# Graph transformer layer: linear attention, gated feed-forward, edge-masked attention, routed experts

A Trainium2 kernel in raw Bass, and a series of changes to it. Each change is traced through the code, then its result is given.

The kernel streams weights as numbered quarters through a ring of slots. A DMA fills `raw`, the scalar engine writes a rounded copy to `wsp[:, 0, slot, :]` and raises `w_hi`, and the vector engine writes the remainder to `wsp[:, 1, slot, :]` and raises `w_lo`. The tensor engine takes each quarter with `open_quarter()`, runs the three products in `PASSES` into PSUM, and raises `w_started` at a quarter's first matmul, which tells the scalar engine how far the ring may be refilled. Linear attention, a gated feed-forward, 16 masked attention heads taken in pairs and 10 expert slots follow one another, with rows scattered and gathered through `xs_dram` and `ys_dram`. Every engine runs its own stream, and a `Tally` keeps a running count from which waits take their values, inside and outside the hardware loops made by `repeat`.

## The inputs

The reference program's inputs, by name, type and shape:

~~~text
x: float32 [384, 1024]
src: int32 [6144]
dst: int32 [6144]
edge_type_5: int32 [6144]
L0_gnn_edge_type_weights: float32 [4]
L0_gnn_wq: float32 [1024, 1024]
L0_gnn_bq: float32 [1024]
L0_gnn_wk: float32 [1024, 1024]
L0_gnn_bk: float32 [1024]
L0_gnn_wv: float32 [1024, 1024]
L0_gnn_bv: float32 [1024]
L0_gnn_wiq: float32 [1024, 1024]
L0_gnn_biq: float32 [1024]
L0_gnn_wik: float32 [1024, 1024]
L0_gnn_bik: float32 [1024]
L0_gnn_wiv: float32 [1024, 1024]
L0_gnn_biv: float32 [1024]
L0_gnn_wo: float32 [1024, 1024]
L0_gnn_bo: float32 [1024]
L0_mix_Wqkv: float32 [1024, 3072]
L0_mix_bqkv: float32 [3072]
L0_mix_Wg: float32 [1024, 341]
L0_mix_bg: float32 [341]
L0_mix_Wu: float32 [1024, 341]
L0_mix_bu: float32 [341]
L0_mix_Wd: float32 [341, 1024]
L0_mix_bd: float32 [1024]
L0_mix_g1: float32 [1024]
L0_mix_b1: float32 [1024]
L0_mix_g2: float32 [1024]
L0_mix_b2: float32 [1024]
L0_ffn_switch_w: float32 [1024, 8]
L0_ffn_switch_b: float32 [8]
L0_ffn_w1: float32 [8, 1024, 512]
L0_ffn_b1: float32 [8, 512]
L0_ffn_w2: float32 [8, 512, 1024]
L0_ffn_b2: float32 [8, 1024]
~~~

## The kernel

This version passes the check below. Parts that the changes do not touch are left out, as marked.

~~~python
from contextlib import ExitStack, contextmanager
import concourse.bass as bass
from concourse import mybir
ALU = mybir.AluOpType
ACT = mybir.ActivationFunctionType
F32 = mybir.dt.float32
F32R = mybir.dt.float32r
I32 = mybir.dt.int32
AX_X = mybir.AxisListType.X
P = 128
N = 384
NT = N // P
D = 1024
KT = D // P
HEADS = 16
PAIRS = HEADS // 2
DH = D // HEADS
E_EDGES = 6144
EC = E_EDGES // P
GROUP = 3
PIECES = EC // GROUP
FH = 341
FHT = 3
EXPERTS = 8
F = 512
SLOTS = (N - EXPERTS) // P + EXPERTS
RING = 4
HALF = 512
NONE = -1.0e30
PASSES = ((0, 0), (0, 1), (1, 0))
B_MQ, B_MK, B_Q, B_K, B_V, B_IQ, B_IK, B_IV, B_G, B_U = 0, 8, 16, 24, 32, 40, 48, 56, 64, 67
NBIAS = 70
C_ID, C_TRI, C_ONE, C_W8, C_SLOT, C_EXP = 0, 128, 256, 384, 392, 392 + SLOTS * EXPERTS
C_SPARE = C_EXP + 1
NCONST = C_SPARE + EC
R_LOGIT, R_MAX, R_NMAX, R_EXP, R_SUM, R_PROB, R_HOT, R_FIRST, R_RANK, R_TOTAL, R_POS = range(11)
Q_MQ, Q_MK, Q_MV, Q_GQ, Q_GK, Q_GV, Q_GU = 0, 8, 16, 24, 32, 40, 48
Q_DOWN = Q_GU + 2 * FHT
Q_PAIR = Q_DOWN + 3
Q_WO = Q_PAIR + 3 * PAIRS
Q_MOE = Q_WO + 8
QE = 8
class Tally:
    def __init__(self, n=0):
        self.n, self.i, self.per = n, None, 0
    @property
    def value(self):
        return self.n if self.i is None else self.i * self.per + self.n
    def add(self, n=1):
        self.n += n
        return self.value
@contextmanager
def repeat(engine, times, per):
    first = {t: t.n for t in per}
    with engine.Fori(0, times) as i:
        for t, n in per.items():
            t.i, t.per = i, n
        yield i
    for t, n in per.items():
        assert t.n == first[t] + n, (t.n, first[t], n)
        t.n, t.i = first[t] + n * times, None
def slot_of(q):
    if q < Q_PAIR:
        return q % RING
    if q < Q_WO:
        return 1 + (q - Q_PAIR) % 3
    return (q - Q_WO) % RING
def graph_layer(nc, x, rowb, cols, consts, later, src_rows, dst_rows, src_cols, dst_cols, type_cols,
                type_weights, w_stream, w_experts, switch_w, b12, out):
    with ExitStack() as ctx:
        def sb(name, shape, dt=F32):
            return ctx.enter_context(nc.sbuf_tensor(name, shape, dt))
        def sem(name):
            return ctx.enter_context(nc.semaphore(name))
# ... lines 75 to 86 left out
        vt = sb("vt", [P, N])
        diag = sb("diag", [P, P])
        rowbuf = sb("rowbuf", [P, 2, D])
        bias = sb("bias", [P, NBIAS])
        cst = sb("cst", [P, NCONST])
        swt = sb("swt", [P, KT, EXPERTS])
        sbias = sb("sbias", [P, NT * EXPERTS])
        ones_r = sb("ones_r", [P, 2], F32R)
        slot_hot = sb("slot_hot", [P, P], F32R)
        ei = sb("ei", [P, 3, EC], I32)
        ef = sb("ef", [P, 6, EC])
        eidx = sb("eidx", [P, EC], I32)
        tw = sb("tw", [P, 4, 4])
        dup = sb("dup", [P, EC])
        stats = sb("stats", [P, NT, 2, 6])
        mv = sb("mv", [P, NT, 2])
        rs = sb("rs", [P, NT, 2])
        half = sb("half", [P, 1])
        waited = sb("waited", [P, 1])
        den = sb("den", [P, 2 * NT])
        smx = sb("smx", [P, 2, NT])
        snm = sb("snm", [P, 2, NT])
        ssum = sb("ssum", [P, 2, NT])
        sinv = sb("sinv", [P, 2, NT])
        rt = sb("rt", [P, 11, NT * EXPERTS])
        cum = sb("cum", [P, 4, 12])
        slotc = sb("slotc", [P, SLOTS, EXPERTS])
        slote = sb("slote", [P, 3, SLOTS])
        posi = sb("posi", [P, NT], I32)
        rowi = sb("rowi", [P, SLOTS], I32)
        ident = cst[:, C_ID:C_ID + P]
        tri = cst[:, C_TRI:C_TRI + P]
        ones = cst[:, C_ONE:C_ONE + P]
        maskflat = maskb[:].rearrange("p t n -> p (t n)")
        probs = work[:].rearrange("p (s t n) -> p s t n", s=2, t=NT)
        edge_rows = [rowbuf[:].rearrange("p a b -> p (a b)")[:, 768 * n:768 * (n + 1)].bitcast(I32)
                     .rearrange("p (a b) -> p a b", a=2) for n in range(2)]
# ... lines 124 to 130 left out
        ps = ctx.enter_context(nc.psum_tensor("ps", [P, 8, HALF], F32))
        table = nc.dram_tensor("edge_table", [N * N + P * EC, 1], F32).ap()
        xs_dram = nc.dram_tensor("slot_x", [SLOTS * P, D], F32).ap()
        ys_dram = nc.dram_tensor("slot_y", [SLOTS * P, D], F32).ap()
# ... lines 135 to 151 left out
        hid_hi, hid_lo = sem("hid_hi"), sem("hid_lo")
        down_ready, down_sum, mix_done = sem("down_ready"), sem("down_sum"), sem("mix_done")
        s_ready, s_max, s_exp, s_norm = sem("s_ready"), sem("s_max"), sem("s_exp"), sem("s_norm")
        pt_ready, pt_hi, pt_lo = sem("pt_ready"), sem("pt_hi"), sem("pt_lo")
# ... lines 156 to 178 left out
        def set_banks(t):
            return ps[:, 2 + 2 * t:4 + 2 * t, :].rearrange("p a (b c) -> p (a b) c", c=P)
        def whole(a):
            return ps[:, a:a + 2, :].rearrange("p a b -> p (a b)")
# ... lines 183 to 188 left out
            def load(row, slot, split):
                if split is not None:
                    sp.wait_ge(w_lo, split)
                sp.dma_start(raw[:, slot, :], w_stream[bass.ds(row, P), :]).then_inc(raw_in[slot], 16)
            def load_piece(first, buf, read):
                for k, r in enumerate((src_rows, dst_rows)):
                    if read is not None:
                        sp.wait_ge(piece_done, read)
                    sp.dma_start(edge_rows[buf][:, k, :],
                                 r[bass.ds(first, N)].partition_broadcast(P)).then_inc(piece_in[buf], 16)
# ... lines 199 to 222 left out
            def expert_rows(s, first):
                r = sp.value_load(rowi[0:1, bass.ds(s, 1)], min_val=0, max_val=(EXPERTS - 1) * QE * P)
                return [sp.snap(r + (first + j) * P) for j in range(4)]
            def load_expert(row, j, split):
                sp.wait_ge(w_lo, split)
                sp.dma_start(raw[:, j, :], w_experts[bass.ds(row, P), :]).then_inc(raw_in[j], 16)
# ... lines 229 to 242 left out
        def _(pool):
            step, rows_in = Tally(), Tally()
            R_BV, R_G1, R_B1, R_BD, R_G2, R_B2, R_BO, R_SW = range(8)
            def then(ins):
                ins.then_inc(pool_step, 1)
                pool.wait_ge(pool_step, step.add())
            def load_row(k, buf):
                pool.dma_start(rowbuf[:, buf, :], rowb[k].partition_broadcast(P)).then_inc(rowb_in, 16)
                rows_in.add(16)
# ... lines 252 to 257 left out
            def rstd(t, n):
                pool.wait_ge(stats_done, n + 1)
                then(nc.gpsimd.tensor_scalar(rs[:, t, 0:1], mv[:, t, 1:2], 1e-5, None, ALU.add))
                nc.gpsimd.tensor_tensor(rs[:, t, 1:2], rs[:, t, 0:1], half[:], ALU.pow).then_inc(rstd_done, 1)
# ... lines 262 to 307 left out
            for s in range(SLOTS):
                pool.dma_start(xs_dram[s * P:(s + 1) * P, :], rowbuf[:, 0, :]).then_inc(zero_out, 16)
            pool.wait_ge(zero_out, 16 * SLOTS)
            load_row(R_G2, 0)
            load_row(R_B2, 1)
# ... lines 313 to 331 left out
            for t in range(NT):
                rstd(t, 3 * NT + t)
            pool.wait_ge(zero_out, 16 * SLOTS)
            pool.wait_ge(pos_done, 1)
            for t in range(NT):
                pool.wait_ge(x2_done, t + 1)
                src = rowbuf[:, t, :] if t < 2 else work[:, 0:D]
                pool.indirect_dma_start(
                    out=xs_dram, out_offset=bass.IndirectOffsetOnAxis(ap=posi[:, t:t + 1], axis=0),
                    in_=src, in_offset=None).then_inc(xs_out, 16)
            pool.wait_ge(y_out, 16 * SLOTS)
            for t in range(NT):
                dst = rowbuf[:, t, :] if t < 2 else work[:, 0:D]
# ... lines 345 to 348 left out
        def _(act):
# ... lines 350 to 353 left out
            def prep(slot):
                act.wait_ge(raw_in[slot], used[slot].add(16))
                if q_no.i is not None or q_no.n >= RING:
                    act.wait_ge(w_started, q_no.value - 1)
                nc.scalar.activation(wsp[:, 0, slot, :], raw[:, slot, :], ACT.Copy).then_inc(w_hi, 1)
                q_no.add()
            def acc_part(dst, rows, b):
                bank = acc.n % 2
                act.wait_ge(acc_ready, acc.add())
                nc.scalar.activation(dst, ps[rows, bank, 0:N], ACT.Identity, bias=b).then_inc(acc_hi, 1)
# ... lines 364 to 374 left out
            def elu_step(m, j):
                bank = acc.n % 2
                if acc.i is not None or acc.n:
                    act.wait_ge(acc_free, acc.value)
                act.wait_ge(acc_ready, acc.add())
                b = bias[:, bass.ds(m + B_MQ, 1)]
                nc.scalar.activation(elu_e, ps[:, bank, 0:N], ACT.Exp, bias=b).then_inc(elu_parts, 1)
                nc.scalar.activation(elu_r, ps[:, bank, 0:N], ACT.Relu, bias=b).then_inc(elu_parts, 1)
                prep((j + 2) % RING)
                act.wait_ge(acc_free, acc.value)
                return acc.n
            def elu_hi_part(big, m):
                nc.scalar.activation(feat[big][:, 0, bass.ds(m, 1), :], elu_s, ACT.Copy).then_inc(elu_hi, 1)
            for j in range(RING):
                elu_step(j, j)
                elu_hi_part(1, j)
            with repeat(act, 1, turn) as i:
                for j in range(RING):
                    elu_step(i * RING + (RING + j), j)
                    elu_hi_part(1, i * RING + (RING + j))
            with repeat(act, 2, turn) as i:
                for j in range(RING):
                    elu_step(i * RING + (2 * RING + j), j)
# ... lines 398 to 409 left out
            for n, b0 in enumerate((B_Q, B_K, B_V)):
                with repeat(act, 2, turn) as i:
                    for j in range(RING):
                        m = i * RING + j
                        acc_part(feat[1 + n][:, 0, bass.ds(m, 1), :], everyone, bias[:, bass.ds(m + b0, 1)])
                        prep((j + 2) % RING)
            for t in range(NT):
                act.wait_ge(tr_ready, NT + t + 1)
                nc.scalar.activation(feat[0][:, 0, :, t * P:(t + 1) * P], set_banks(t), ACT.Copy).then_inc(tr_hi, 1)
            for m in range(FHT):
                bank = acc.n % 2
                act.wait_ge(acc_free, acc.value)
                act.wait_ge(acc_ready, acc.add())
                nc.scalar.activation(gate, ps[:, bank, 0:N], ACT.Silu, bias=bias[:, B_G + m:B_G + m + 1])\
                    .then_inc(acc_free, 1)
                prep(slot_of(q_no.n))
                act.wait_ge(acc_free, acc.add())
                nc.scalar.activation(pt[:, 0, m, :], hid, ACT.Copy).then_inc(hid_hi, 1)
                prep(slot_of(q_no.n))
            prep(slot_of(q_no.n))
            prep(slot_of(q_no.n))
            act.wait_ge(down_ready, NT)
            prep(slot_of(q_no.n))
            exp_no, pt_no = Tally(), Tally()
            def exps(s):
                act.wait_ge(s_max, exp_no.add())
                for t in range(NT):
                    nc.scalar.activation(probs[:, s, t, :], probs[:, s, t, :], ACT.Exp,
                                         bias=snm[:, s, t:t + 1], scale=DH ** -0.5,
                                         accum_out=ssum[:, s, t:t + 1]).then_inc(s_exp, 1)
            def pt_part(s):
                act.wait_ge(pt_ready, pt_no.add())
                nc.scalar.activation(pt[:, 0, :, :], ps[:, 2 + 3 * s:5 + 3 * s, 0:N], ACT.Copy).then_inc(pt_hi, 1)
            def head_rows(s):
                return slice(s * DH, (s + 1) * DH)
            def pair(p, first, last):
                if not first:
                    exps(0)
                    exps(1)
                acc_part(qp[:, 0, :], everyone, bias[:, bass.ds(p + B_IQ, 1)])
                prep(3)
                if not first:
                    pt_part(0)
                acc_part(kp[:, 0, :], everyone, bias[:, bass.ds(p + B_IK, 1)])
                prep(0 if last else 1)
                if not first:
                    acc_part(feat[0][head_rows(0), 0, bass.ds(p - 1, 1), :], head_rows(0), 0.0)
                    pt_part(1)
                acc.add()
                prep(1 if last else 2)
                if not first:
                    acc_part(feat[0][head_rows(1), 0, bass.ds(p - 1, 1), :], head_rows(1), 0.0)
                bank = acc.n % 2
                act.wait_ge(acc_ready, acc.add())
                nc.scalar.activation(vp[:, 0, :, :], ps[:, bank, 0:N].rearrange("p (t d) -> p t d", t=NT),
                                     ACT.Copy).then_inc(acc_hi, 1)
            pair(0, True, False)
            with repeat(act, PAIRS - 2, {q_no: 3, acc: 6, exp_no: 2, pt_no: 2,
                                         used[1]: 16, used[2]: 16, used[3]: 16}) as i:
                pair(i + 1, False, False)
            pair(PAIRS - 1, False, True)
            exps(0)
            exps(1)
# ... lines 473 to 475 left out
            for q in range(Q_WO + 2, Q_MOE):
                prep(slot_of(q))
            act.wait_ge(b12_in, 16)
            nc.scalar.activation(bigs[3][0:EXPERTS, 0, 0:F + D], work[0:EXPERTS, 0:F + D], ACT.Copy)\
# ... lines 480 to 492 left out
            nc.scalar.activation(pt[0:EXPERTS, 0, 0, :], ps[0:EXPERTS, 1, 0:N], ACT.Copy).then_inc(hott_copied, 1)
            xt, h_no, y_no, ht = Tally(2 * NT), Tally(), Tally(), Tally()
            act.wait_ge(xs_out, 16 * NT)
            act.dma_start(rowbuf[:, 0, :], xs_dram[0:P, :]).then_inc(xs_in, 16)
            def split_slot():
                act.wait_ge(tr_ready, xt.add())
                nc.scalar.activation(bigs[1][:, 0, 0:D], whole(2), ACT.Copy).then_inc(tr_hi, 1)
            def prep_x(slot):
                act.wait_ge(raw_in[slot], used[slot].add(16))
                act.wait_ge(w_started, q_no.value - 2)
                nc.scalar.activation(wsp[:, 0, slot, :], raw[:, slot, :], ACT.Copy).then_inc(w_hi, 1)
                q_no.add()
            def gelu():
                act.wait_ge(h_ready, h_no.add())
                nc.scalar.activation(h_buf, ps[:, 0, :], ACT.Gelu_apprx_tanh).then_inc(h_act, 1)
            def split_hidden():
                act.wait_ge(ht_ready, ht.add())
                nc.scalar.activation(bigs[2][:, 0, 0:F], ps[:, 1, :], ACT.Copy).then_inc(ht_hi, 1)
            def first_half_of_y(i):
                act.wait_ge(y_ready, y_no.add())
                act.wait_ge(y_out, i * 16)
                nc.scalar.activation(y_buf[:, 0:HALF], ps[:, 4, :], ACT.Copy).then_inc(y_half0, 1)
            def store_y(i):
                row = act.snap(i * P)
                act.wait_ge(y_half0, y_no.value)
                act.wait_ge(y_half1, y_no.value)
                act.dma_start(ys_dram[bass.ds(row, P), :], y_buf).then_inc(y_out, 16)
            prep_x(0)
            prep_x(1)
            split_slot()
            act.dma_start(rowbuf[:, 0, :], xs_dram[P:2 * P, :]).then_inc(xs_in, 16)
            for j in (2, 3, 0, 1):
                prep_x(j)
            gelu()
            split_slot()
            split_hidden()
            def slot_turn(i, last):
                if not last:
                    row = act.snap(i * P + 2 * P)
                    act.dma_start(rowbuf[:, 0, :], xs_dram[bass.ds(row, P), :]).then_inc(xs_in, 16)
                for j in (2, 3, 0, 1):
                    prep_x(j)
                gelu()
                if not last:
                    split_slot()
                for j in (2, 3, 0, 1):
                    prep_x(j)
                first_half_of_y(i)
                split_hidden()
                store_y(i)
            with repeat(act, SLOTS - 2, {q_no: QE, xt: 1, h_no: 1, y_no: 1, ht: 1,
                                         **{u: 32 for u in used}}) as i:
                slot_turn(i, False)
            slot_turn(SLOTS - 2, True)
            prep_x(2)
            prep_x(3)
            first_half_of_y(SLOTS - 1)
            store_y(SLOTS - 1)
        @block.vector
        def _(dve):
            q_no, step = Tally(), Tally()
            acc, hi_no = Tally(), Tally()
            everyone = slice(0, P)
            def then(ins):
                ins.then_inc(dve_step, 1)
                dve.wait_ge(dve_step, step.add())
            def lo(dst, value, hi):
                return nc.vector.tensor_tensor(dst, value, hi.bitcast(F32), ALU.subtract)
            def prep(slot):
                dve.wait_ge(w_hi, q_no.add())
                lo(wsp[:, 1, slot, :], raw[:, slot, :], wsp[:, 0, slot, :]).then_inc(w_lo, 1)
            def acc_part(dst, hi, rows, b):
                bank = acc.n % 2
                acc.add()
                dve.wait_ge(acc_hi, hi_no.add())
                nc.vector.scalar_tensor_tensor(out=dst, in0=ps[rows, bank, 0:N], scalar=b, in1=hi.bitcast(F32),
                                               op0=ALU.add, op1=ALU.subtract).then_inc(acc_free, 1)
            def statistics(t):
                for c in range(2):
                    ins = nc.vector.bn_stats(stats[:, t, c, :], tok[:, t, c * HALF:(c + 1) * HALF])
                then(ins)
                nc.vector.bn_aggr(mv[:, t, :], stats[:, t, :, :].rearrange("p a b -> p (a b)"))\
                    .then_inc(stats_done, 1)
            turn = {q_no: RING, acc: RING, hi_no: RING}
            nc.vector.memset(ones_r[:].bitcast(F32), 1.0).then_inc(ones_set, 1)
            for t in range(NT):
# ... lines 579 to 673 left out
            for n, b0 in enumerate((B_Q, B_K, B_V)):
                with repeat(dve, 2, turn) as i:
                    for j in range(RING):
                        m = i * RING + j
# ... lines 678 to 684 left out
            for m in range(FHT):
                prep(slot_of(q_no.n))
                acc.add()
                bank = acc.n % 2
                dve.wait_ge(acc_free, acc.value)
                if m:
                    dve.wait_ge(hid_lo, m)
                dve.wait_ge(acc_ready, acc.add())
                nc.vector.scalar_tensor_tensor(out=hid, in0=ps[:, bank, 0:N], scalar=bias[:, B_U + m:B_U + m + 1],
                                               in1=gate, op0=ALU.add, op1=ALU.mult).then_inc(acc_free, 1)
                prep(slot_of(q_no.n))
                dve.wait_ge(hid_hi, m + 1)
                lo(pt[:, 1, m, :], hid, pt[:, 0, m, :]).then_inc(hid_lo, 1)
            for _ in range(3):
                prep(slot_of(q_no.n))
            for t in range(NT):
                dve.wait_ge(bd_added, t + 1)
                dve.wait_ge(down_ready, t + 1)
                nc.vector.tensor_tensor(tok[:, t, :], tok[:, t, :], whole(2 + 2 * t), ALU.add).then_inc(down_sum, 1)
                dve.wait_ge(down_sum, t + 1)
                statistics(t)
            s_no, exp_no, norm_no, pt_no = Tally(), Tally(), Tally(), Tally()
            def maxima(s):
                dve.wait_ge(s_ready, s_no.add())
                nc.vector.memset(waited[:], 0.0)
                for t in range(NT):
                    ins = nc.vector.tensor_tensor_reduce(
                        out=probs[:, s, t, :], in0=ps[:, 2 + 3 * s + t, 0:N], in1=maskb[:, t, :], scale=1.0,
                        scalar=3.0 * NONE, op0=ALU.add, op1=ALU.max, accum_out=smx[:, s, t:t + 1])
                then(ins)
                nc.vector.tensor_scalar(snm[:, s, :], smx[:, s, :], -DH ** -0.5, None, ALU.mult).then_inc(s_max, 1)
            def normalise(s):
                dve.wait_ge(s_exp, exp_no.add(NT))
                then(nc.vector.reciprocal(sinv[:, s, :], ssum[:, s, :]))
                for t in range(NT):
                    ins = nc.vector.tensor_scalar(probs[:, s, t, :], probs[:, s, t, :], sinv[:, s, t:t + 1],
                                                  None, ALU.mult)
                ins.then_inc(s_norm, 1)
            def pt_part(s):
                dve.wait_ge(pt_hi, pt_no.add())
                lo(pt[:, 1, :, :], ps[:, 2 + 3 * s:5 + 3 * s, 0:N], pt[:, 0, :, :]).then_inc(pt_lo, 1)
            def head_rows(s):
                return slice(s * DH, (s + 1) * DH)
            def out_part(s, p):
                f = feat[0][head_rows(s), :, bass.ds(p, 1), :]
                acc_part(f[:, 1, :, :], f[:, 0, :, :], head_rows(s), 0.0)
            def pair(p, first, last):
                if not first:
                    normalise(0)
                acc_part(qp[:, 1, :], qp[:, 0, :], everyone, bias[:, bass.ds(p + B_IQ, 1)])
                prep(3)
                if not first:
                    normalise(1)
                    pt_part(0)
                acc_part(kp[:, 1, :], kp[:, 0, :], everyone, bias[:, bass.ds(p + B_IK, 1)])
                prep(0 if last else 1)
                if not first:
                    out_part(0, p - 1)
                    pt_part(1)
                bank = acc.n % 2
                dve.wait_ge(acc_ready, acc.add())
                nc.vector.tensor_scalar(vt[:], ps[:, bank, 0:N], bias[:, bass.ds(p + B_IV, 1)], None, ALU.add)\
                    .then_inc(acc_free, 1)
                prep(1 if last else 2)
                if not first:
                    out_part(1, p - 1)
                acc_part(vp[:, 1, :, :].rearrange("p t d -> p (t d)"), vp[:, 0, :, :].rearrange("p t d -> p (t d)"),
# ... lines 752 to 754 left out
            dve.wait_ge(mask_in, 16)
            pair(0, True, False)
            with repeat(dve, PAIRS - 2, {q_no: 3, acc: 6, hi_no: 5, s_no: 2, exp_no: 2 * NT, pt_no: 2,
                                         step: 4}) as i:
                pair(i + 1, False, False)
            pair(PAIRS - 1, False, True)
            normalise(0)
            normalise(1)
# ... lines 763 to 787 left out
            def tile3(k):
                return rt[:, k, :].rearrange("p (t e) -> p t e", t=NT)
            def spread(a):
                return a.unsqueeze(2).to_broadcast([P, NT, EXPERTS])
# ... lines 792 to 818 left out
            cmp = slotc[:]
            slots = cst[:, C_SLOT:C_SLOT + SLOTS * EXPERTS].rearrange("p (s e) -> p s e", s=SLOTS)
            then(nc.vector.tensor_tensor(cmp, end.unsqueeze(1).to_broadcast([P, SLOTS, EXPERTS]), slots, ALU.is_le))
            then(nc.vector.reduce_sum(slote[:, 0, :], cmp, AX_X))
            then(nc.vector.tensor_scalar(slote[:, 1, :], slote[:, 0, :], float(EXPERTS - 1), None, ALU.min))
            then(nc.vector.tensor_scalar(slote[:, 2, :], slote[:, 1, :], cst[:, C_EXP:C_EXP + 1], None, ALU.is_equal))
            nc.vector.tensor_scalar(rowi[:], slote[:, 1, :], float(QE * P), None, ALU.mult).then_inc(route_done, 1)
            first = rt[:, R_FIRST, 0:EXPERTS]
            then(nc.vector.tensor_tensor(first, end, nblk, ALU.subtract))
# ... lines 828 to 835 left out
            then(nc.vector.reciprocal(rt[:, R_PROB, 0:NT], rt[:, R_SUM, 0:NT]))
            for t in range(NT):
                dve.wait_ge(b2_ready, t + 1)
                nc.vector.scalar_tensor_tensor(out=tok[:, t, :], in0=whole(4), scalar=rt[:, R_PROB, t:t + 1],
                                               in1=tok[:, t, :], op0=ALU.mult, op1=ALU.add).then_inc(b2_added, 1)
            xt, y_no, ht, slot_no = Tally(2 * NT), Tally(), Tally(), Tally()
            def hot_slot(s):
                nc.vector.tensor_copy(slot_hot[0:EXPERTS, :],
                                      slote[0:EXPERTS, 2, bass.ds(s, 1)].to_broadcast([EXPERTS, P]))\
                    .then_inc(slot_set, 1)
            def split_slot():
                dve.wait_ge(tr_hi, xt.add())
                lo(bigs[1][:, 1, 0:D], whole(2), bigs[1][:, 0, 0:D]).then_inc(tr_free, 1)
            def split_hidden():
                dve.wait_ge(ht_hi, ht.add())
                lo(bigs[2][:, 1, 0:F], ps[:, 1, :], bigs[2][:, 0, 0:F]).then_inc(ht_lo, 1)
            def second_half_of_y(i):
                dve.wait_ge(y_ready, y_no.add())
                dve.wait_ge(y_out, i * 16)
                nc.vector.tensor_copy(y_buf[:, HALF:D], ps[:, 5, :]).then_inc(y_half1, 1)
            prep(0)
            prep(1)
            split_slot()
            hot_slot(0)
            for j in (2, 3, 0, 1):
                prep(j)
            split_slot()
            hot_slot(1)
            split_hidden()
            def slot_turn(i, last):
                for j in (2, 3, 0, 1):
                    prep(j)
                if not last:
                    split_slot()
                    hot_slot(i + 2)
                for j in (2, 3, 0, 1):
                    prep(j)
                second_half_of_y(i)
                split_hidden()
            with repeat(dve, SLOTS - 2, {q_no: QE, xt: 1, y_no: 1, ht: 1}) as i:
                slot_turn(i, False)
            slot_turn(SLOTS - 2, True)
            prep(2)
            prep(3)
            second_half_of_y(SLOTS - 1)
            dve.wait_ge(b2_added, NT)
            for t in range(NT):
                src = rowbuf[:, t, :] if t < 2 else work[:, 0:D]
                dve.wait_ge(yg_in[t], 16)
                nc.vector.scalar_tensor_tensor(out=tok[:, t, :], in0=src, scalar=rt[:, R_PROB, t:t + 1],
                                               in1=tok[:, t, :], op0=ALU.mult, op1=ALU.add).then_inc(sum_done, 1)
        @block.tensor
        def _(pe):
            q_no, acc = Tally(), Tally()
            def open_quarter():
                pe.wait_ge(w_lo, q_no.add())
            def open_acc():
                bank = acc.n % 2
                if acc.i is not None or acc.n >= 2:
                    pe.wait_ge(acc_free, acc.value - 1)
                acc.add()
                return bank
            def feature_major(slot, moving):
                open_quarter()
                bank = open_acc()
                for k in range(KT):
                    for n, (a, b) in enumerate(PASSES):
                        ins = nc.tensor.matmul(ps[:, bank, 0:N], wsp[:, a, slot, k * P:(k + 1) * P],
                                               moving[:, b, k, :], start=(k == 0 and n == 0),
                                               stop=(k == KT - 1 and n == 2))
                        if k == 0 and n == 0:
                            ins.then_inc(w_started, 1)
                ins.then_inc(acc_ready, 1)
            def token_major(slot, j, stationary, banks, ready):
                open_quarter()
                for t in range(NT):
                    for kk in range(2):
                        k = 2 * j + kk
                        for n, (a, b) in enumerate(PASSES):
                            ins = nc.tensor.matmul(ps[:, banks + t, :], stationary[:, b, k, t * P:(t + 1) * P],
                                                   wsp[:, a, slot, kk * HALF:(kk + 1) * HALF],
                                                   start=(k == 0 and n == 0), stop=(k == KT - 1 and n == 2))
                            if t == 0 and kk == 0 and n == 0:
                                ins.then_inc(w_started, 1)
                    if j == 3:
                        ins.then_inc(ready, 1)
            turn = {q_no: RING, acc: RING}
            pe.wait_ge(const_in, 32)
            for t in range(NT):
# ... lines 925 to 939 left out
            for mt in range(NT):
                bank = open_acc()
                for k in range(KT):
                    for n, (a, b) in enumerate(PASSES):
                        ins = nc.tensor.matmul(ps[:, bank, 0:N], feat[2][:, a, k, mt * P:(mt + 1) * P],
                                               feat[1][:, b, k, :], start=(k == 0 and n == 0),
                                               stop=(k == KT - 1 and n == 2))
                ins.then_inc(acc_ready, 1)
            pe.wait_ge(acc_free, acc.value)
            pe.wait_ge(tm_lo, 2 * NT)
            pe.wait_ge(ones_set, 1)
            for t in range(NT):
# ... lines 952 to 954 left out
                for mt in range(NT):
                    for a in range(2):
                        nc.tensor.matmul(ps[:, b0 + 2, 0:2], pt[:, a, mt, t * P:(t + 1) * P], ones_r[:],
                                         start=(mt == 0 and a == 0), stop=(mt == NT - 1 and a == 1))
                for h in range(2):
                    for mt in range(NT):
                        for n, (a, b) in enumerate(PASSES):
                            ins = nc.tensor.matmul(ps[:, b0 + h, :], pt[:, a, mt, t * P:(t + 1) * P],
                                                   tokv[3][:, b, mt, h * HALF:(h + 1) * HALF],
                                                   start=(mt == 0 and n == 0), stop=(mt == NT - 1 and n == 2))
                ins.then_inc(num_ready, 1)
            for _ in range(3):
                with repeat(pe, 2, turn):
                    for j in range(RING):
                        feature_major(j, feat[0])
            pe.wait_ge(num_free, NT)
            for t in range(NT):
                pe.wait_ge(x1_done, t + 1)
                for k in range(KT):
                    ins = nc.tensor.transpose(set_banks(t)[:, k, :], tok[:, t, k * P:(k + 1) * P], ident)
                ins.then_inc(tr_ready, 1)
            pe.wait_ge(tr_free, 2 * NT)
            for q in range(Q_GU, Q_DOWN):
                feature_major(slot_of(q), feat[0])
            pe.wait_ge(hid_lo, FHT)
            for t in range(NT):
                for h in range(2):
                    for k in range(FHT):
                        blk = h * FHT + k
                        slot, kk = slot_of(Q_DOWN + blk // 2), blk % 2
                        if t == 0 and kk == 0:
                            open_quarter()
                        for n, (a, b) in enumerate(PASSES):
                            ins = nc.tensor.matmul(ps[:, 2 + 2 * t + h, :], pt[:, b, k, t * P:(t + 1) * P],
                                                   wsp[:, a, slot, kk * HALF:(kk + 1) * HALF],
                                                   start=(k == 0 and n == 0), stop=(k == FHT - 1 and n == 2))
                            if t == 0 and n == 0 and kk == 0:
                                ins.then_inc(w_started, 1)
                ins.then_inc(down_ready, 1)
            pt_no, norm_no, s_no = Tally(), Tally(), Tally()
            def transpose_probs(s):
                pe.wait_ge(s_norm, norm_no.add())
                for mt in range(NT):
                    for t in range(NT):
                        ins = nc.tensor.transpose(ps[:, 2 + 3 * s + mt, t * P:(t + 1) * P],
                                                  probs[:, s, t, mt * P:(mt + 1) * P], ident)
                ins.then_inc(pt_ready, 1)
            def attend(s):
                pe.wait_ge(pt_lo, pt_no.add())
                bank = open_acc()
                for mt in range(NT):
                    for n, (a, b) in enumerate(PASSES):
                        ins = nc.tensor.matmul(ps[:, bank, 0:N], vp[:, a, mt, :], pt[:, b, mt, :],
                                               start=(mt == 0 and n == 0), stop=(mt == NT - 1 and n == 2))
                ins.then_inc(acc_ready, 1)
            def scores(s):
                rows = slice(s * DH, (s + 1) * DH)
                for t in range(NT):
                    for n, (a, b) in enumerate(PASSES):
                        ins = nc.tensor.matmul(ps[:, 2 + 3 * s + t, 0:N], qp[rows, a, t * P:(t + 1) * P],
                                               kp[rows, b, :], start=(n == 0), stop=(n == 2))
                ins.then_inc(s_ready, 1)
            def pair(first, last):
                feature_major(1, feat[1])
                if not first:
                    transpose_probs(0)
                feature_major(2, feat[2])
                if not first:
                    attend(0)
                    transpose_probs(1)
                feature_major(3, feat[3])
                if not first:
                    attend(1)
                pe.wait_ge(acc_free, acc.value if first else acc.value - 1)
                bank = open_acc()
                for mt in range(NT):
# ... lines 1031 to 1034 left out
            pe.wait_ge(down_sum, NT)
            pair(True, False)
            with repeat(pe, PAIRS - 2, {q_no: 3, acc: 6, norm_no: 2, pt_no: 2}):
                pair(False, False)
# ... lines 1039 to 1090 left out
            def load_tokens():
                pe.wait_ge(xs_in, xs_no.add(16))
                for k in range(KT):
                    ins = nc.tensor.transpose(whole(2)[:, k * P:(k + 1) * P], rowbuf[:, 0, k * P:(k + 1) * P], ident)
                ins.then_inc(tr_ready, 1)
            def up(first):
                pe.wait_ge(tr_free, xt.add())
                if not first:
                    pe.wait_ge(h_act, h_act_no.add())
# ... lines 1100 to 1114 left out
            def down(first):
                pe.wait_ge(ht_lo, ht_no.add())
                if not first:
                    pe.wait_ge(y_half0, y_no.add())
                    pe.wait_ge(y_half1, y_no.value)
                for j in range(4):
                    open_quarter()
# ... lines 1122 to 1131 left out
            def transpose_hidden():
                pe.wait_ge(h_act, h_act_no.value + 1)
                for k in range(F // P):
                    ins = nc.tensor.transpose(ps[:, 1, k * P:(k + 1) * P], h_buf[:, k * P:(k + 1) * P], ident)
                ins.then_inc(ht_ready, 1)
# ... lines 1137 to 1139 left out
            transpose_hidden()
            def slot_turn(first, last):
                up(False)
                if not last:
                    load_tokens()
                down(first)
                transpose_hidden()
# ... lines 1147 to 1151 left out
def _feature_quarters(w):
    k, n = w.shape
    return w.reshape(k // 128, 128, n // 128, 128).transpose(2, 1, 0, 3).reshape(-1, 1024)
def _token_quarters(w):
    k, n = w.shape
    return w.reshape(k // 256, 2, 128, n // 512, 512).transpose(3, 0, 2, 1, 4).reshape(-1, 1024)
def kernel(**inputs):
# ... lines 1159 to 1187 left out
    row8[0:NT * EXPERTS] = _np.tile(ff("switch_b"), NT)
    rowb = _np.stack([bq[2 * D:], mx("g1"), mx("b1"), mx("bd"), mx("g2"), mx("b2"), g("bo"), row8])
    r = _np.arange(P)
    consts = _np.concatenate([
        _np.eye(P), (r[:, None] < r[None, :]).astype(f32), _np.ones((P, P)),
        _np.tile(_np.arange(EXPERTS, 0, -1), (P, 1)),
        _np.tile(_np.repeat(_np.arange(SLOTS), EXPERTS), (P, 1)), r[:, None],
# ... lines 1195 to 1207 left out
    aps = [nc.dram_tensor("in_" + k, v.shape, _mybir.dt.from_np(v.dtype), kind="ExternalInput").ap()
           for k, v in arrays.items()]
    out = nc.dram_tensor("out_dram", (N, D), _mybir.dt.float32, kind="ExternalOutput").ap()
# ... lines 1211 to 1214 left out
~~~

## The check

Each version is built for the chip and then run in the instruction-level simulator with its race detector on. The run must end, and the outputs must be finite and agree with the reference within bounds. A version can fail by a data race (a PSUM bank conflict among them), a semaphore race, a deadlock, NaN or inf, wrong values, a read of memory that it has not written, or a refusal by the build. The simulator fills memory that was never written with NaN and refuses most reads of bytes that still belong to an earlier tile.

## Change 1, to the kernel above

~~~diff
--- before.py
+++ after.py
@@ -102,7 +102,6 @@
         mv = sb("mv", [P, NT, 2])
         rs = sb("rs", [P, NT, 2])
         half = sb("half", [P, 1])
-        waited = sb("waited", [P, 1])
         den = sb("den", [P, 2 * NT])
         smx = sb("smx", [P, 2, NT])
         snm = sb("snm", [P, 2, NT])
@@ -706,7 +705,6 @@
             s_no, exp_no, norm_no, pt_no = Tally(), Tally(), Tally(), Tally()
             def maxima(s):
                 dve.wait_ge(s_ready, s_no.add())
-                nc.vector.memset(waited[:], 0.0)
                 for t in range(NT):
                     ins = nc.vector.tensor_tensor_reduce(
                         out=probs[:, s, t, :], in0=ps[:, 2 + 3 * s + t, 0:N], in1=maskb[:, t, :], scale=1.0,
@@ -982,8 +980,6 @@
                     for k in range(FHT):
                         blk = h * FHT + k
                         slot, kk = slot_of(Q_DOWN + blk // 2), blk % 2
-                        if t == 0 and kk == 0:
-                            open_quarter()
                         for n, (a, b) in enumerate(PASSES):
                             ins = nc.tensor.matmul(ps[:, 2 + 2 * t + h, :], pt[:, b, k, t * P:(t + 1) * P],
                                                    wsp[:, a, slot, kk * HALF:(kk + 1) * HALF],
~~~

The change drops the `waited` buffer with its `memset` in `maxima`, and removes the `open_quarter()` call from the tensor engine's down-projection loop. Two things are to be checked: whether the first `tensor_tensor_reduce` in `maxima` still reads `ps` only after `s_ready` is reached, and whether each down-projection matmul, and each later `open_quarter()`, still follows the `w_lo` increment for the `wsp` slot it reads.

`dve.wait_ge(s_ready, s_no.add())` stands directly above the reductions, and `s_ready` is raised by the last of the nine matmuls in `scores(s)`. The `memset` wrote only `waited` and carried no `then_inc`, so the wait now falls on the first `tensor_tensor_reduce` itself. That place holds.

`Q_DOWN` is 54, so the down-projection reads quarters 54, 55 and 56 in slots 2, 3 and 0. In the vector stream the third `hid_lo` increment follows `prep` of 54 and 55, so `pe.wait_ge(hid_lo, FHT)` covers those two. `prep` of 56 comes after it. On the scalar engine that `prep` waits for `w_started` at 55, raised by the first matmul of quarter 54.

Of the down-projection's matmuls, the write of `wsp[:, 0, 0, :]` is therefore ordered after only that one. The tensor engine runs on to `blk` 4 at `t` 0, whose first two passes read `wsp[:, 0, 0, 0:512]`, and nothing orders read and write. A second fault comes later in its stream: quarter 59 in `pair` waits for `w_lo` at 57 instead of 60.

Verdict: it fails with a data race.

Result: the version failed with a data race.

~~~text
RaceCondition: Single-core race (core 0)
WRITE(wsp) without proper synchronization with prior op READ(wsp) which is PE instruction #1454, but this WRITE is only synchronized with PE instructions through #1441.
Prior Instruction I-4375 :  PE Matmult out=[dt.float32@ps_set+1536:[[4096, 128], [1, 512]]] in=[dt.float32r@wsp_set:[[8192, 128], [1, 512]], dt.float32r@pt_set+1536:[[2304, 128], [1, 128]]] start_tensor_calc=False stop_tensor_calc=False tile_size=(128, 128) tile_position=(0, 0) 
Current Instruction I-1442 : ACT Activation wait:S[w_started]>=55 out=[dt.float32r@wsp_set:[[8192, 128], [1, 1024]]] in=[dt.float32@raw_set:[[4096, 128], [1, 1024]], 0, 1, 0] func=ActivationFunctionType.Copy  update:S[w_hi]++1
~~~

## Change 2, to the kernel above

~~~diff
--- before.py
+++ after.py
@@ -426,10 +426,8 @@
                 act.wait_ge(acc_free, acc.add())
                 nc.scalar.activation(pt[:, 0, m, :], hid, ACT.Copy).then_inc(hid_hi, 1)
                 prep(slot_of(q_no.n))
-            prep(slot_of(q_no.n))
-            prep(slot_of(q_no.n))
-            act.wait_ge(down_ready, NT)
-            prep(slot_of(q_no.n))
+            for _ in range(3):
+                prep(slot_of(q_no.n))
             exp_no, pt_no = Tally(), Tally()
             def exps(s):
                 act.wait_ge(s_max, exp_no.add())
@@ -510,10 +508,11 @@
                 nc.scalar.activation(bigs[2][:, 0, 0:F], ps[:, 1, :], ACT.Copy).then_inc(ht_hi, 1)
             def first_half_of_y(i):
                 act.wait_ge(y_ready, y_no.add())
-                act.wait_ge(y_out, i * 16)
+                if not isinstance(i, int) or i:
+                    act.wait_ge(y_out, i * 16)
                 nc.scalar.activation(y_buf[:, 0:HALF], ps[:, 4, :], ACT.Copy).then_inc(y_half0, 1)
             def store_y(i):
-                row = act.snap(i * P)
+                row = i * P if isinstance(i, int) else act.snap(i * P)
                 act.wait_ge(y_half0, y_no.value)
                 act.wait_ge(y_half1, y_no.value)
                 act.dma_start(ys_dram[bass.ds(row, P), :], y_buf).then_inc(y_out, 16)
@@ -528,7 +527,7 @@
             split_hidden()
             def slot_turn(i, last):
                 if not last:
-                    row = act.snap(i * P + 2 * P)
+                    row = i * P + 2 * P if isinstance(i, int) else act.snap(i * P + 2 * P)
                     act.dma_start(rowbuf[:, 0, :], xs_dram[bass.ds(row, P), :]).then_inc(xs_in, 16)
                 for j in (2, 3, 0, 1):
                     prep_x(j)
@@ -540,9 +539,10 @@
                 first_half_of_y(i)
                 split_hidden()
                 store_y(i)
-            with repeat(act, SLOTS - 2, {q_no: QE, xt: 1, h_no: 1, y_no: 1, ht: 1,
+            slot_turn(0, False)
+            with repeat(act, SLOTS - 3, {q_no: QE, xt: 1, h_no: 1, y_no: 1, ht: 1,
                                          **{u: 32 for u in used}}) as i:
-                slot_turn(i, False)
+                slot_turn(i + 1, False)
             slot_turn(SLOTS - 2, True)
             prep_x(2)
             prep_x(3)
@@ -851,7 +851,8 @@
                 lo(bigs[2][:, 1, 0:F], ps[:, 1, :], bigs[2][:, 0, 0:F]).then_inc(ht_lo, 1)
             def second_half_of_y(i):
                 dve.wait_ge(y_ready, y_no.add())
-                dve.wait_ge(y_out, i * 16)
+                if not isinstance(i, int) or i:
+                    dve.wait_ge(y_out, i * 16)
                 nc.vector.tensor_copy(y_buf[:, HALF:D], ps[:, 5, :]).then_inc(y_half1, 1)
             prep(0)
             prep(1)
@@ -872,8 +873,9 @@
                     prep(j)
                 second_half_of_y(i)
                 split_hidden()
-            with repeat(dve, SLOTS - 2, {q_no: QE, xt: 1, y_no: 1, ht: 1}) as i:
-                slot_turn(i, False)
+            slot_turn(0, False)
+            with repeat(dve, SLOTS - 3, {q_no: QE, xt: 1, y_no: 1, ht: 1}) as i:
+                slot_turn(i + 1, False)
             slot_turn(SLOTS - 2, True)
             prep(2)
             prep(3)
~~~

The change turns the three `prep` calls after the gate loop into a plain loop without the `down_ready` wait, and peels the first `slot_turn` on `act` and `dve`, skipping its `y_out` wait. Two things are to be checked: whether all down-projection matmuls reading the `wsp` slot that the third `prep` rewrites finish before that write, and whether the peeled turns keep every count and row index aligned.

The loops before the gate loop call `prep((j + 2) % RING)`, two quarters ahead of the tensor engine, so `act` enters the gate loop at `q_no` 50 and leaves it at 56. The three plain calls prepare quarters 56, 57 and 58, and `slot_of(58)` is 1 + 1 % 3 = 2. Slot 2 also holds quarter 54, since 54 % 4 is 2.

The third call waits for `w_started` at 57. In the down-projection that count comes from `blk` 4 at `t` 0, the first matmul of quarter 56. The loop over `t` is outermost, so `blk` 0 and 1 read slot 2 again for `t` 1 and `t` 2, after that increment. No wait left on `act` covers them, and the `Copy` into `wsp[:, 0, 2, :]` can overwrite weights those matmuls still read.

The peeled turns are aligned. `SLOTS` is 10: turn 0 loads row 256, seven trips with `i + 1` load rows 384 to 1152, and the skipped wait was for `y_out` at 0. The race on slot 2 comes long before them.

Verdict: it fails with a data race.

Result: the version failed with a data race.

~~~text
RaceCondition: Single-core race (core 0)
WRITE(wsp) without proper synchronization with prior op READ(wsp) which is PE instruction #1460, but this WRITE is only synchronized with PE instructions through #1453.
Prior Instruction I-4452 :  PE Matmult out=[dt.float32@ps_set+2048:[[4096, 128], [1, 512]]] in=[dt.float32r@wsp_set+2048:[[8192, 128], [1, 512]], dt.float32r@pt_set+1280:[[2304, 128], [1, 128]]] start_tensor_calc=False stop_tensor_calc=False tile_size=(128, 128) tile_position=(0, 0) 
Current Instruction I-1448 : ACT Activation wait:S[w_started]>=57 out=[dt.float32r@wsp_set+2048:[[8192, 128], [1, 1024]]] in=[dt.float32@raw_set+2048:[[4096, 128], [1, 1024]], 0, 1, 0] func=ActivationFunctionType.Copy  update:S[w_hi]++1
~~~

## Change 3, to the kernel above

~~~diff
--- before.py
+++ after.py
@@ -102,7 +102,6 @@
         mv = sb("mv", [P, NT, 2])
         rs = sb("rs", [P, NT, 2])
         half = sb("half", [P, 1])
-        waited = sb("waited", [P, 1])
         den = sb("den", [P, 2 * NT])
         smx = sb("smx", [P, 2, NT])
         snm = sb("snm", [P, 2, NT])
@@ -706,7 +705,6 @@
             s_no, exp_no, norm_no, pt_no = Tally(), Tally(), Tally(), Tally()
             def maxima(s):
                 dve.wait_ge(s_ready, s_no.add())
-                nc.vector.memset(waited[:], 0.0)
                 for t in range(NT):
                     ins = nc.vector.tensor_tensor_reduce(
                         out=probs[:, s, t, :], in0=ps[:, 2 + 3 * s + t, 0:N], in1=maskb[:, t, :], scale=1.0,
@@ -872,8 +870,9 @@
                     prep(j)
                 second_half_of_y(i)
                 split_hidden()
-            with repeat(dve, SLOTS - 2, {q_no: QE, xt: 1, y_no: 1, ht: 1}) as i:
-                slot_turn(i, False)
+            slot_turn(0, False)
+            with repeat(dve, SLOTS - 3, {q_no: QE, xt: 1, y_no: 1, ht: 1}) as i:
+                slot_turn(i + 1, False)
             slot_turn(SLOTS - 2, True)
             prep(2)
             prep(3)
~~~

The change drops the `waited` buffer with its `memset` in `maxima`, and peels the first `slot_turn` out of the `dve` loop, which then runs one iteration fewer with `i + 1`. Two things are to be checked: whether the first `tensor_tensor_reduce` in `maxima` is ordered after the `s_ready` wait without the `memset`, and whether the peeled turn's `y_out` wait, `hot_slot` index and tallies match the original turns.

`maxima` opens with `dve.wait_ge(s_ready, s_no.add())`, and the three reductions follow it in the vector stream. The Trainium skill's page "PSUM — Partial Sum Buffer" states that the vector queue is strict FIFO, so none of them passes the wait. `s_ready` is raised on the last of nine matmuls in `scores(s)`, and matmuls complete in program order, so all three banks are written by then. The `memset` had no `then_inc` and wrote only `waited`; `step: 4` still counts one `then` in each of two `maxima` calls and two `normalise` calls per trip.

`SLOTS` is 10. `slot_turn(0, False)` waits for `y_out` at 0, which holds at once, and sets `hot_slot(2)`. The loop makes seven trips with `i + 1` from 1 to 7, so `hot_slot` receives 3 to 9 and the `y_out` waits are 16 to 112. `slot_turn(SLOTS - 2, True)` continues with 8.

The peeled turn adds 8 to `q_no` and 1 each to `xt`, `y_no` and `ht`, exactly the amounts `repeat` lists per trip. After seven more trips the totals are 64 and 8, so every later wait has its count.

Verdict: it passes the check.

Result: the version passed the check.

## Change 4, to the kernel above

~~~diff
--- before.py
+++ after.py
@@ -102,7 +102,6 @@
         mv = sb("mv", [P, NT, 2])
         rs = sb("rs", [P, NT, 2])
         half = sb("half", [P, 1])
-        waited = sb("waited", [P, 1])
         den = sb("den", [P, 2 * NT])
         smx = sb("smx", [P, 2, NT])
         snm = sb("snm", [P, 2, NT])
@@ -510,10 +509,11 @@
                 nc.scalar.activation(bigs[2][:, 0, 0:F], ps[:, 1, :], ACT.Copy).then_inc(ht_hi, 1)
             def first_half_of_y(i):
                 act.wait_ge(y_ready, y_no.add())
-                act.wait_ge(y_out, i * 16)
+                if not isinstance(i, int) or i:
+                    act.wait_ge(y_out, i * 16)
                 nc.scalar.activation(y_buf[:, 0:HALF], ps[:, 4, :], ACT.Copy).then_inc(y_half0, 1)
             def store_y(i):
-                row = act.snap(i * P)
+                row = i * P if isinstance(i, int) else act.snap(i * P)
                 act.wait_ge(y_half0, y_no.value)
                 act.wait_ge(y_half1, y_no.value)
                 act.dma_start(ys_dram[bass.ds(row, P), :], y_buf).then_inc(y_out, 16)
@@ -706,7 +706,6 @@
             s_no, exp_no, norm_no, pt_no = Tally(), Tally(), Tally(), Tally()
             def maxima(s):
                 dve.wait_ge(s_ready, s_no.add())
-                nc.vector.memset(waited[:], 0.0)
                 for t in range(NT):
                     ins = nc.vector.tensor_tensor_reduce(
                         out=probs[:, s, t, :], in0=ps[:, 2 + 3 * s + t, 0:N], in1=maskb[:, t, :], scale=1.0,
~~~

The change drops the `waited` buffer with its `memset` in `maxima`, skips the `y_out` wait in `first_half_of_y` for a literal zero, and computes the row in `store_y` in Python for literal indices. Two things are to be checked: whether the `s_ready` wait still orders the first `tensor_tensor_reduce` in `maxima`, and whether the literal-index calls keep their needed `y_out` waits and correct `ys_dram` rows.

The `memset` in `maxima` wrote only `waited` and raised no semaphore. The line above it, `dve.wait_ge(s_ready, s_no.add())`, stays, and the reductions come next on the same in-order queue. `scores(s)` raises `s_ready` with its ninth and last matmul, so banks `2 + 3 * s` to `4 + 3 * s` hold finished scores when the first reduction reads them. `smx` and `snm` are still separated by `then(ins)`.

`first_half_of_y` is called from `slot_turn` and once directly. In the loop `i` comes from `engine.Fori`, a run-time value and no Python int, so `not isinstance(i, int)` is true and the wait is emitted for every trip, the one with value 0 included. The literal calls pass `SLOTS - 2` = 8 and `SLOTS - 1` = 9, both non-zero, so the waits for `y_out` at 128 and 144 remain. The skip is never taken.

In `store_y` those two literals give rows 1024 and 1152, the same products `act.snap` held. Each store covers 128 rows, and the last one ends at row 1279 of the 1280 in `ys_dram`. Loop trips still use `act.snap(i * P)`.

Verdict: it passes the check.

Result: the version passed the check.

## Change 5, on top of change 4

~~~diff
--- before.py
+++ after.py
@@ -102,6 +102,7 @@
         mv = sb("mv", [P, NT, 2])
         rs = sb("rs", [P, NT, 2])
         half = sb("half", [P, 1])
+        waited = sb("waited", [P, 1])
         den = sb("den", [P, 2 * NT])
         smx = sb("smx", [P, 2, NT])
         snm = sb("snm", [P, 2, NT])
@@ -528,7 +529,7 @@
             split_hidden()
             def slot_turn(i, last):
                 if not last:
-                    row = act.snap(i * P + 2 * P)
+                    row = i * P + 2 * P if isinstance(i, int) else act.snap(i * P + 2 * P)
                     act.dma_start(rowbuf[:, 0, :], xs_dram[bass.ds(row, P), :]).then_inc(xs_in, 16)
                 for j in (2, 3, 0, 1):
                     prep_x(j)
@@ -540,9 +541,10 @@
                 first_half_of_y(i)
                 split_hidden()
                 store_y(i)
-            with repeat(act, SLOTS - 2, {q_no: QE, xt: 1, h_no: 1, y_no: 1, ht: 1,
+            slot_turn(0, False)
+            with repeat(act, SLOTS - 3, {q_no: QE, xt: 1, h_no: 1, y_no: 1, ht: 1,
                                          **{u: 32 for u in used}}) as i:
-                slot_turn(i, False)
+                slot_turn(i + 1, False)
             slot_turn(SLOTS - 2, True)
             prep_x(2)
             prep_x(3)
@@ -706,6 +708,7 @@
             s_no, exp_no, norm_no, pt_no = Tally(), Tally(), Tally(), Tally()
             def maxima(s):
                 dve.wait_ge(s_ready, s_no.add())
+                nc.vector.memset(waited[:], 0.0)
                 for t in range(NT):
                     ins = nc.vector.tensor_tensor_reduce(
                         out=probs[:, s, t, :], in0=ps[:, 2 + 3 * s + t, 0:N], in1=maskb[:, t, :], scale=1.0,
@@ -850,7 +853,8 @@
                 lo(bigs[2][:, 1, 0:F], ps[:, 1, :], bigs[2][:, 0, 0:F]).then_inc(ht_lo, 1)
             def second_half_of_y(i):
                 dve.wait_ge(y_ready, y_no.add())
-                dve.wait_ge(y_out, i * 16)
+                if not isinstance(i, int) or i:
+                    dve.wait_ge(y_out, i * 16)
                 nc.vector.tensor_copy(y_buf[:, HALF:D], ps[:, 5, :]).then_inc(y_half1, 1)
             prep(0)
             prep(1)
@@ -871,8 +875,9 @@
                     prep(j)
                 second_half_of_y(i)
                 split_hidden()
-            with repeat(dve, SLOTS - 2, {q_no: QE, xt: 1, y_no: 1, ht: 1}) as i:
-                slot_turn(i, False)
+            slot_turn(0, False)
+            with repeat(dve, SLOTS - 3, {q_no: QE, xt: 1, y_no: 1, ht: 1}) as i:
+                slot_turn(i + 1, False)
             slot_turn(SLOTS - 2, True)
             prep(2)
             prep(3)
~~~

The change restores the `waited` `memset` in `maxima`, peels the first `slot_turn` on `act` and `dve`, and skips the `y_out` wait there when the index is a literal zero. Two things are to be checked: whether both halves of `y_buf` are free to be written in the peeled turn without that wait, and whether the shortened loops with `i + 1` keep semaphore counts and `xs_dram` rows aligned.

The peeled turn calls `first_half_of_y(0)` and `second_half_of_y(0)`, and the waits they drop ask for `y_out` at 0 × 16 = 0. Any semaphore count meets that at once, so these waits ordered nothing: no store has yet read `y_buf`. `y_ready` still guards the PSUM reads, and `store_y(0)` waits for `y_half0` and `y_half1` at 1. In the loop the index is a run-time value, so turn 1 waits for `y_out` at 16, the full count of the first store, before either half is rewritten.

`SLOTS` is 10, and both loops make seven trips with `i + 1` from 1 to 7, followed by the literal 8. The prologue loads `xs_dram` rows 0 and 128, turn 0 loads row 256, and the trips load 384 to 1152: ten loads, the last ending at row 1279 of 1280. On `dve`, `hot_slot` receives 2, then 3 to 9.

The peeled `act` turn adds 8 to `q_no`, 32 to each `used`, and 1 to `xt`, `h_no`, `y_no` and `ht`, as `repeat` lists. The `dve` tallies advance by 8, 1, 1 and 1. All waits keep their values.

Verdict: it passes the check.

Result: the version passed the check.

## Change 6, on top of change 3

~~~diff
--- before.py
+++ after.py
@@ -102,6 +102,7 @@
         mv = sb("mv", [P, NT, 2])
         rs = sb("rs", [P, NT, 2])
         half = sb("half", [P, 1])
+        waited = sb("waited", [P, 1])
         den = sb("den", [P, 2 * NT])
         smx = sb("smx", [P, 2, NT])
         snm = sb("snm", [P, 2, NT])
@@ -425,10 +426,8 @@
                 act.wait_ge(acc_free, acc.add())
                 nc.scalar.activation(pt[:, 0, m, :], hid, ACT.Copy).then_inc(hid_hi, 1)
                 prep(slot_of(q_no.n))
-            prep(slot_of(q_no.n))
-            prep(slot_of(q_no.n))
-            act.wait_ge(down_ready, NT)
-            prep(slot_of(q_no.n))
+            for _ in range(3):
+                prep(slot_of(q_no.n))
             exp_no, pt_no = Tally(), Tally()
             def exps(s):
                 act.wait_ge(s_max, exp_no.add())
@@ -509,10 +508,11 @@
                 nc.scalar.activation(bigs[2][:, 0, 0:F], ps[:, 1, :], ACT.Copy).then_inc(ht_hi, 1)
             def first_half_of_y(i):
                 act.wait_ge(y_ready, y_no.add())
-                act.wait_ge(y_out, i * 16)
+                if not isinstance(i, int) or i:
+                    act.wait_ge(y_out, i * 16)
                 nc.scalar.activation(y_buf[:, 0:HALF], ps[:, 4, :], ACT.Copy).then_inc(y_half0, 1)
             def store_y(i):
-                row = act.snap(i * P)
+                row = i * P if isinstance(i, int) else act.snap(i * P)
                 act.wait_ge(y_half0, y_no.value)
                 act.wait_ge(y_half1, y_no.value)
                 act.dma_start(ys_dram[bass.ds(row, P), :], y_buf).then_inc(y_out, 16)
@@ -527,7 +527,7 @@
             split_hidden()
             def slot_turn(i, last):
                 if not last:
-                    row = act.snap(i * P + 2 * P)
+                    row = i * P + 2 * P if isinstance(i, int) else act.snap(i * P + 2 * P)
                     act.dma_start(rowbuf[:, 0, :], xs_dram[bass.ds(row, P), :]).then_inc(xs_in, 16)
                 for j in (2, 3, 0, 1):
                     prep_x(j)
~~~

The change restores the `waited` buffer without its `memset`, removes the `down_ready` wait among the three `prep` calls after the gate loop, and handles literal indices in the `act` slot functions. Two things are to be checked: whether every down-projection matmul reading the `wsp` slot that the third `prep` rewrites is finished by then, and whether the unpeeled `act` loop still agrees with the peeled `dve` loop on `y_out` counts.

On `act` the gate loop starts at `q_no` 50, because the preceding loops prepare two quarters ahead, and its six `prep` calls bring it to 56. The three calls of the new loop prepare 56, 57 and 58 in slots 0, 1 and 2. The last one waits for `w_started` at 57.

That count is raised at `t` 0 by `blk` 4, the first matmul of quarter 56. Slot 2 still holds quarter 54, and the outer loop over `t` returns to it in `blk` 0 and 1 for `t` 1 and `t` 2. With the `down_ready` wait gone, nothing orders those reads before the `Copy` into `wsp[:, 0, 2, :]`, so they can meet the weights of quarter 58.

The `y_out` counts agree. In the version it starts from, `dve` already peels turn 0, waits for 0 and then for 16 to 112. The `act` loop runs `i` from 0 to 7 as a run-time value and keeps each `i * 16`; the literals 8 and 9 are non-zero. For `waited` the diff adds only the buffer line, with no instruction on it. The race is on slot 2.

Verdict: it fails with a data race.

Result: the version failed with a data race.

~~~text
RaceCondition: Single-core race (core 0)
WRITE(wsp) without proper synchronization with prior op READ(wsp) which is PE instruction #1460, but this WRITE is only synchronized with PE instructions through #1453.
Prior Instruction I-4409 :  PE Matmult out=[dt.float32@ps_set+2048:[[4096, 128], [1, 512]]] in=[dt.float32r@wsp_set+2048:[[8192, 128], [1, 512]], dt.float32r@pt_set+1280:[[2304, 128], [1, 128]]] start_tensor_calc=False stop_tensor_calc=False tile_size=(128, 128) tile_position=(0, 0) 
Current Instruction I-1448 : ACT Activation wait:S[w_started]>=57 out=[dt.float32r@wsp_set+2048:[[8192, 128], [1, 1024]]] in=[dt.float32@raw_set+2048:[[4096, 128], [1, 1024]], 0, 1, 0] func=ActivationFunctionType.Copy  update:S[w_hi]++1
~~~
